# A change to a kernel

A Trainium2 kernel in raw Bass. Each change is traced through the code before it is run; then its result is given, and at the end why.

## The inputs

From the reference program:

~~~python
kernel_name = 'mk_gnn_preln_d4_gnn_r32_3cae65'
~~~

The reference program's inputs, by name, type and shape:

~~~text
x: float32 [3125, 128]
src: int32 [50000]
dst: int32 [50000]
edge_attr_64: float32 [50000, 64]
edge_weight: float32 [50000]
L0_gnn_fc_w: float32 [128, 128]
L0_gnn_fc_b: float32 [128]
L0_gnn_conv_w: float32 [2, 128, 128]
L0_gnn_conv_b: float32 [2, 128]
L0_gnn_bn_gamma: float32 [3, 128]
L0_gnn_bn_beta: float32 [3, 128]
L1_gnn_W_node: float32 [128, 128]
L1_gnn_W_edge: float32 [128, 64]
L1_gnn_a: float32 [4, 96]
L2_gnn_Wq: float32 [128, 128]
L2_gnn_bq: float32 [128]
L2_gnn_Wk: float32 [128, 128]
L2_gnn_bk: float32 [128]
L2_gnn_Wv: float32 [128, 128]
L2_gnn_bv: float32 [128]
L2_gnn_Wo: float32 [128, 128]
L2_gnn_bo: float32 [128]
L3_gnn_Wt: float32 [2, 128, 128]
L3_gnn_bt: float32 [2, 128]
L3_gnn_Wg: float32 [2, 128]
L3_gnn_bg: float32 [2]
~~~

## The kernel

This version passes the check below. Parts that the changes do not touch are left out, as marked.

~~~python
import concourse.bass as bass
from concourse import mybir
from contextlib import ExitStack
F32 = mybir.dt.float32
# ... lines 5 to 10 stand in the diff
P = 128
D = 128
N = 3125
E = 50000
NB = (N + P - 1) // P
NP = NB * P
TAIL = N - (NB - 1) * P
LANES = 125
COLS = E // LANES
BATCH = 16
BATCHES = COLS // BATCH
KEYS = 32
# ... lines 23 to 29 stand in the diff
ITERS = GROUPS // RING
LONG = 8
REC = 8
# ... lines 33 to 50 stand in the diff
PASSES = ["sum", "sum", "part", "part", "block", "block"]
HEADS = {2: 4, 3: H}
WIDTH = {0: D, 1: D, 2: D + 4, 3: 2 * D, 4: D, 5: D}
DEEP = 8
SW = {k: D + HEADS[k] for k in HEADS}
WW = {2: D + 8, 3: D + 2 * H + 1}
def groups_before(k, kinds):
# ... lines 58 to 67 stand in the diff
    yield 0
    with eng.Fori(1, n, 1) as i:
        yield i
def rounds(eng, n):
    yield 0
    with eng.Fori(1, n - 1, 1) as i:
        yield i
    yield n - 1
def eights(eng, peeled):
    for g in range(LONG * peeled):
        yield g, g % LONG, g // LONG
    with eng.Fori(peeled, GROUPS // LONG, 1) as i:
        for u in range(LONG):
            yield LONG * i + u, u, i
    for g in range(GROUPS // LONG * LONG, GROUPS):
# ... lines 83 to 94 stand in the diff
    return [(PACKS_A_GROUP * (g - FIRST_PACK) + r, r) for r in range(PACKS_A_GROUP if g >= FIRST_PACK else 0)]
def pairs(eng):
    for p in range(4):
        yield p, p, 0
    with eng.Fori(1, PAIRS // 4, 1) as i:
# ... lines 100 to 104 left out
    (step, count) = ap.ap[-1]
# ... lines 106 to 108 left out
def there(g, before=GROUPS):
    return not isinstance(g, int) or 0 <= g < before
def gnn_kernel(nc, x, src, dst, edge_attr, edge_weight, fc_w, fc_b, conv_w, conv_b, bn_gamma, bn_beta,
               W_node, W_edge, a_vec, Wq, bq, Wk, bk, Wv, bv, Wo, bo, Wt, bt, Wg, bg, out):
    ctx = ExitStack()
    with ctx:
        def sb(name, shape, dt=F32):
            return ctx.enter_context(nc.sbuf_tensor(name, shape, dt))
        def sem(name):
            return ctx.enter_context(nc.semaphore(name))
        rec_dram = nc.dram_tensor("rec_dram", (P * TILES + (P - LANES) * COLS, REC), F32).ap()
# ... lines 120 to 129 stand in the diff
        ident = sb("ident", [P, P])
        tri = sb("tri", [P, P])
# ... lines 132 to 134 left out
        pool2 = sb("pool2", [P, 13104])
        rows = pool2[:, 0:RING * G * D].rearrange("p (a t f) -> p a t f", a=RING, t=G)
        OH = pool2[:, RING * G * D:2 * RING * G * D].rearrange("p (a t n) -> p a t n", a=RING, t=G)
        FT = pool2[:, 13104 - NP:13104]
        arena = sb("arena", [P, 3 * NB * D + NB * 8 + 2 * TILES * H])
        big = arena[:, 0:3 * NB * D + NB * 8]
        ZT = big[:, 0:NP]
        HT = big[:, NP:2 * NP]
# ... lines 143 to 174 left out
        recS = sb("recS", [P, TILES, REC])
        S = arena[:, 3 * NB * D + NB * 8:3 * NB * D + NB * 8 + TILES * H]
        recU = S[:, :].rearrange("p (t r) -> p t r", r=REC)
        key = sb("key", [P, TILES])
        blk_i = sb("blk_i", [P, TILES], I32)
        MT = arena[:, 3 * NB * D + NB * 8 + TILES * H:3 * NB * D + NB * 8 + 2 * TILES * H]
# ... lines 181 to 194 left out
        tot = sb("tot", [P, NB])
        within = sb("within", [P, NB])
        of_block = sb("of_block", [P, 4])
        of_block_i = sb("of_block_i", [P, 1], I32)
        tcount = sb("tcount", [P, 4, NB])
# ... lines 200 to 231 left out
        last = sb("last", [P, TILES])
# ... lines 233 to 238 left out
        rtab = arena[:, DEEP * G * WIDTH[2]:DEEP * G * WIDTH[2] + (PAIRS + 1) * SLOTS * 4]
        def by_slot(ap):
            return ap.rearrange("p (h t) -> p t h", t=SLOTS)
        sg16 = sb("sg16", [P, 2, 2 * G, H])
        full = sb("full", [P, P])
# ... lines 244 to 249 stand in the diff
        COUNTED = G * (P + NB)
        counts = [pool2[0:LANES, COUNTED // 2 * i:COUNTED // 2 * (i + 1)].bitcast(BF16) for i in range(12)]
# ... lines 252 to 254 left out
        ohd = pool2[0:LANES, 0:COLS * KEYS // 2].bitcast(BF16).rearrange("p (c k) -> p c k", k=KEYS)
# ... lines 256 to 263 left out
        SMALL0 = 13104 - NP + 4 * COLS
# ... lines 265 to 267 left out
        looked = pool2[0:LANES, SMALL0 + 916:SMALL0 + 916 + BATCH]
        counted = [big[:, LOOK0 + 400 * i:LOOK0 + 400 * (i + 1)].rearrange("p (q j s) -> p q j s", q=4, j=4) for i in range(2)]
        quarter = pool2[:, SMALL0 + 1508:SMALL0 + 1512]
        identb = pool2[:, SMALL0 + 932:SMALL0 + 932 + P // 2].bitcast(BF16)
        same_key = pool2[:, SMALL0 + 996:SMALL0 + 996 + P]
# ... lines 273 to 304 stand in the diff
        rows8 = [rows[:, i] for i in range(RING)]
        rows8 += [ACC[:, G * D * i:G * D * (i + 1)].rearrange("p (t f) -> p t f", t=G) for i in range(3)]
# ... lines 307 to 330 left out
        s_pre = sem("s_pre")
# ... lines 332 to 389 left out
        s_itemrow = sem("s_itemrow")
        s_itemv = sem("s_itemv")
        s_itemp = sem("s_itemp")
        s_itemc = sem("s_itemc")
        s_kept_items = [sem(f"s_kept_items{i}") for i in range(PACKS_A_GROUP)]
        s_cast = sem("s_cast")
# ... lines 396 to 398 left out
        s_part = sem("s_part")
# ... lines 400 to 402 left out
        s_bite = s_dstb
# ... lines 404 to 441 left out
        s_dve = sem("s_dve")
# ... lines 443 to 481 left out
        def _(sp):
# ... lines 483 to 495 left out
            sp.dma_start(rec_rows, recS[:, :, :].rearrange("p t r -> p (t r)")).then_inc(s_recinit, 16)
# ... lines 497 to 505 left out
            for k, v in enumerate([bq, bk, bv]):
                sp.dma_start(bqkv[:, k, :], v.rearrange("(o f) -> o f", o=1).broadcast_to([P, D])).then_inc(s_load_w, 16)
            sp.dma_start(bgb[:, :], bg.rearrange("(o f) -> o f", o=1).broadcast_to([P, 2])).then_inc(s_load_w, 16)
            TABS = {0: TAB[:, :, 0:D], 1: TAB[:, :, 0:D], 2: TAB[:, :, 0:D + 4],
                    3: QKV[:, :, D:3 * D]}
            def store(to, of, landed, c, n):
                if n == 4:
                    sp.dma_start(to[c * 4 * P:(c + 1) * 4 * P, :].rearrange("(b p) f -> p b f", p=P), of[:, 4 * c:4 * c + 4, :]).then_inc(landed, 16)
                else:
# ... lines 515 to 525 stand in the diff
                store(tab_dram[0], TABS[0], s_stored[0], c, n)
            for r in range(3):
                sp.wait_ge(s_scat[r], 16 * G * ((COLS // G - 1 - r) // 3 + 1))
            sp.dma_start(recU[:, 0:EARLY, :].rearrange("p t r -> p (t r)"), rec_rows[:, 0:EARLY * REC]).then_inc(s_recf, 16)
            sp.dma_start(recU[:, EARLY:TILES, :].rearrange("p t r -> p (t r)"), rec_rows[:, EARLY * REC:TILES * REC]).then_inc(s_recl, 16)
            for k in range(1, 4):
                for c, n in T_CH:
                    if k == 3:
                        sp.wait_ge(s_kv, 2 * c + (n + 1) // 2)
                    else:
# ... lines 536 to 542 stand in the diff
                    sp.dma_start(tiles[0:3 * P, :].rearrange("(c p) e -> p c e", p=P), dTb[:, 0:3, :]).then_inc(s_dst, 16)
                    sp.dma_start(tiles[3 * P:TILES, :], dTb[0:TILES - 3 * P, 3, :]).then_inc(s_dst, 16)
                    sp.wait_ge(s_dst, 32)
                    for b in range(PACKS):
                        sp.wait_ge(s_itemc, C_PICKS + 2 * (b + 1))
                        sp.dma_start(items_dram[:, PACK * P * b:PACK * P * (b + 1)], packed[b % PACKS_A_GROUP]).then_inc(s_kept_items[b % PACKS_A_GROUP], 16)
                if k in HEADS:
                    n0 = groups_before(k, ("part",))
                    for g in range(GROUPS):
                        if n0 or g >= 4:
                            sp.wait_ge(s_sq, n0 + g - 3)
                        sp.dma_start(dstb[:, g % 4, :, :].rearrange("p t n -> p (t n)"),
                                     dst_dram[g:g + 1, :].broadcast_to([P, G * P])).then_inc(s_dstb[g % 4], 16)
            for b in range(PACKS_A_GROUP):
                sp.wait_ge(s_kept_items[b], 16 * ((PACKS - 1 - b) // PACKS_A_GROUP + 1))
# ... lines 558 to 568 stand in the diff
            sp.wait_ge(s_out, 16 * CHUNKS)
            for k in range(4):
                sp.wait_ge(s_stored[k], 16 * CHUNKS)
        @block.gpsimd
        def _(pool):
            nc.gpsimd.iota(iota_i[:, :], pattern=[[1, 512]], base=0, channel_multiplier=0).then_inc(s_iota, 1)
            nc.gpsimd.iota(lane_i[:, :], pattern=[[0, 1]], base=0, channel_multiplier=1).then_inc(s_iota, 1)
            nc.gpsimd.iota(key_i[:, :], pattern=[[1, P]], base=P, channel_multiplier=-1).then_inc(s_iota, 1)
            nc.gpsimd.memset(rec_all[:, :, :], 0.0).then_inc(s_recbase, 1)
            nc.gpsimd.memset(recS[:, :, :], 0.0).then_inc(s_recz, 1)
            pool.wait_ge(s_recz, 1)
            nc.gpsimd.memset(recS[:, :, R_DST], float(P)).then_inc(s_recdef, 1)
# ... lines 581 to 593 left out
            for k in range(4):
# ... lines 595 to 597 left out
                for g in range(GROUPS):
                    if k == 0 and g == EARLY // G:
                        pool.wait_ge(s_idx, 2)
                    if k in HEADS:
                        to, landed = wide[k][:, g % DEEP], s_slot[g % DEEP]
                        if g >= DEEP:
                            pool.wait_ge(s_msg, groups_before(k, ("part",)) + g - DEEP + 1)
                    elif k in IN_PSUM:
                        to, landed = rows8[g % LONG], s_slot[g % LONG]
                        if g >= LONG:
                            pool.wait_ge(s_part, groups_before(k, ("sum",)) + g - LONG + 1)
                    else:
                        to, landed = rows[:, g % RING], s_rows[g % RING]
# ... lines 611 to 617 left out
        def _(act):
            done = [0]
# ... lines 620 to 623 left out
            def link(ins):
                done[0] += 1
                ins.then_inc(s_act, 1)
                act.wait_ge(s_act, done[0])
# ... lines 628 to 644 left out
            def made(stage, bias=None):
                def work(c, n):
                    g = before(stage, c, MADE)
                    act.wait_ge(s_made, g + 1)
                    to, of = ZT[:, c * 512:c * 512 + n * P], made_bank(stage, c)[:, 0:n * P]
# ... lines 650 to 686 left out
            def pair_counts(c):
                act.wait_ge(s_both, c + 1)
                of = bank[4 + c % 4][:, :].rearrange("p (g k) -> p g k", k=P)
                for j in range(4):
                    lo, hi = KEYS * j, KEYS * (j + 1)
# ... lines 692 to 711 left out
            def sort_records():
                def keep(g, half):
                    act.wait_ge(s_sorted, g + 1)
                    act.sem_inc(s_gate, 1)
                    nc.scalar.activation(recS[:, bass.ds(G * g, G), :],
                                         bank[2][:, 0:G * REC].rearrange("p (t r) -> p t r", r=REC), ACT.Copy).then_inc(s_perm, 1)
# ... lines 718 to 732 left out
                act.wait_ge(s_perm, GROUPS)
                act.sem_inc(s_recs, 1)
            def item_tables():
                for c in range(4):
                    act.wait_ge(s_itemp, c + 3)
                    if c == 0:
                        act.wait_ge(s_itemv, V_TILES)
                    nc.scalar.activation(turned_fields[0:CHUNK_T, c].rearrange("p a e -> p (a e)"), bank[7][0:CHUNK_T, 0:3 * P], ACT.Copy).then_inc(s_itemc, 1)
# ... lines 741 to 748 stand in the diff
                        act.wait_ge(s_itemp, P_PICKS + 2 * b + part + 1)
                        if part == 0 and not peeled:
                            act.wait_ge(s_kept_items[slot], 16 * i)
                        nc.scalar.activation(packed[slot][:, 512 * part:512 * (part + 1)], bank[7][:, :], ACT.Copy).then_inc(s_itemc, 1)
# ... lines 753 to 767 left out
            def part_pass(k):
# ... lines 769 to 772 left out
                def transposed(g, half, slot, loads):
                    act.wait_ge(s_dstb[slot], loads)
# ... lines 775 to 802 left out
                def exponents(p):
# ... lines 804 to 809 left out
                    for half in range(2):
# ... lines 811 to 813 left out
                        to = weighed[k][:, half, :, :]
# ... lines 815 to 870 left out
                if k == 2:
                    act.wait_ge(s_kept, PAIRS)
                    for b0 in range(0, NB, G):
                        n = min(G, NB - b0)
                        _, lasts = nc.values_load_multi_w_load_instructions(
# ... lines 876 to 885 left out
            for layer in range(3):
# ... lines 887 to 896 left out
                for c, n in T_CH:
                    to = HT if layer == 0 else FT
# ... lines 899 to 915 left out
        def _(pe):
# ... lines 917 to 958 left out
            def back(stage):
                def work(c, n):
# ... lines 961 to 971 left out
                    of = HT if stage < 3 else ZT
# ... lines 973 to 1094 left out
            for b in range(BATCHES):
                places(b)
                if b + 1 < BATCHES:
                    turned_keys(b + 1)
# ... lines 1099 to 1111 stand in the diff
                    for step in range(4):
                        buf, kind = 4 * r + step, step % 2
# ... lines 1114 to 1139 left out
            def block_regs(g):
                _, vals = nc.values_load_multi_w_load_instructions(
# ... lines 1142 to 1163 left out
            def sum_pass(k):
                if k in IN_PSUM:
                    return long_pass(k)
                for i in steps(pe, ITERS):
                    for q in range(RING):
# ... lines 1169 to 1176 left out
                        last.then_inc(s_part, 1)
# ... lines 1178 to 1181 left out
            def turn_fields(c):
                pe.wait_ge(s_itemv, V_FIELDS)
                if c:
                    pe.wait_ge(s_itemc, c)
                else:
                    pe.wait_ge(s_etab, (PAIRS + 3) // 4)
                for a in range(3):
                    last = nc.tensor.matmul(bank[7][0:CHUNK_T, P * a:P * (1 + a)], fields[:, a, CHUNK_T * c:CHUNK_T * (c + 1)], identw,
                                            start=True, stop=True)
                last.then_inc(s_itemp, 1)
# ... lines 1192 to 1205 stand in the diff
                    pe.wait_ge(s_itemv, V_TILES + 2 * b + 2)
                pe.wait_ge(s_itemc, C_PICKS + 2 * b + part)
                for j in range(4):
                    lo, hi = P * (4 * part + j), P * (4 * part + j + 1)
                    last = nc.tensor.matmul(bank[7][:, P * j:P * (j + 1)], onehots[slot][0][:, lo:hi], onehots[slot][1][:, lo:hi],
                                            start=True, stop=True)
                last.then_inc(s_itemp, 1)
# ... lines 1213 to 1220 left out
            def long_pass(k):
                edge_columns()
                clear_sums(k)
                for g, slot, i in eights(pe, 2):
                    vals = block_regs(g)
                    pe.wait_ge(s_ohw, G * (GROUPS + g + 1))
                    pe.wait_ge(s_slot[slot], long_loads(slot, i))
# ... lines 1228 to 1237 left out
                    last.then_inc(s_part, 1)
# ... lines 1239 to 1250 left out
            def turn_sums(c, n):
                pe.wait_ge(s_weighted, before(7, c, SUMS) + 1)
                if c >= 2:
                    pe.wait_ge(s_nodes, c - 1)
# ... lines 1255 to 1278 stand in the diff
                n0 = groups_before(k, ("part",))
                p0 = n0 // 2
                ww = WW[k]
                def fetch(g, half):
                    vals = block_regs(g)
# ... lines 1284 to 1367 left out
        def _(dve):
            done = [0]
            asked = [0]
            v = nc.vector
            def link(ins):
                done[0] += 1
                ins.then_inc(s_dve, 1)
                dve.wait_ge(s_dve, done[0])
            def queued(ins):
                done[0] += 1
                ins.then_inc(s_dve, 1)
# ... lines 1379 to 1488 left out
            with dve.Fori(0, NB, 1) as b:
                v.scalar_tensor_tensor(tblk[:, :], iota[:, 0:TILES], tcount[:, 1, bass.ds(b, 1)], tblk[:, :],
                                       ALU.is_ge, ALU.add).then_inc(s_masked, 1)
# ... lines 1492 to 1497 left out
            link(v.tensor_scalar(mreset[:, 0:PAIRS * SLOTS].rearrange("p (a t) -> p a t", t=SLOTS)[:, :, 1:SLOTS],
                                 key[:, :].rearrange("p (a t) -> p a t", t=2 * G), -BIG, None, ALU.mult))
            link(v.tensor_scalar(stat[:, 0, :], tcount[:, 1, :], -1.0, 0.0, ALU.add, ALU.max))
            link(v.tensor_copy(tlast_i[:, :], stat[:, 0, :]))
            link(v.tensor_single_scalar(tlast_i[:, :], tlast_i[:, :], 4, ALU.arith_shift_right))
# ... lines 1503 to 1552 stand in the diff
            for i in rounds(dve, COLS // G // 10):
                for r in range(5):
                    if there(i - 1):
                        dve.wait_ge(s_hmm, 5 * i + r - 4)
                    for both in range(2):
                        g = 10 * i + 2 * r + both
                        for kind, (blk, loc) in enumerate(((e_blk[:, :], rec[:, :, R_DST]), (e_sblk[:, :], e_sloc[:, :]))):
                            buf = 4 * r + 2 * both + kind
                            v.tensor_tensor(ohlo[buf], counting.unsqueeze(1).to_broadcast([LANES, G, P]),
                                            loc[:, bass.ds(G * g, G)].unsqueeze(2).to_broadcast([LANES, G, P]), ALU.is_equal).then_inc(s_hoh, 1)
                            v.tensor_tensor(ohhi[buf], counting[:, 0:NB].unsqueeze(1).to_broadcast([LANES, G, NB]),
                                            blk[:, bass.ds(G * g, G)].unsqueeze(2).to_broadcast([LANES, G, NB]), ALU.is_equal).then_inc(s_hoh, 1)
# ... lines 1565 to 1579 left out
            def norm_stats(c, n, half=HALF):
                for b in range(4 * c, 4 * c + n):
                    queued(v.bn_stats(lnst[:, b, :], X[:, b, :]))
                dve.wait_ge(s_dve, done[0])
# ... lines 1584 to 1609 left out
            def add_to_x(stage):
                def work(c, n):
                    of = turned_back(stage, c, n)
# ... lines 1613 to 1626 left out
            def table_by_degree(stage):
                def work(c, n):
                    of = turned_back(stage, c, n)
# ... lines 1630 to 1640 left out
            def head_table(c, n):
                of = turned_back(3, c, n)
# ... lines 1643 to 1652 left out
            def gated_table(stage):
                def work(c, n):
                    of = turned_back(stage, c, n)
# ... lines 1656 to 1681 left out
            def block_regs(g, n=G):
                _, vals = nc.values_load_multi_w_load_instructions(
# ... lines 1684 to 1708 left out
            def edge_columns():
# ... lines 1710 to 1716 left out
                dve.wait_ge(s_dve, done[0])
# ... lines 1718 to 1728 left out
            def item_fields():
# ... lines 1730 to 1733 left out
                link(v.tensor_single_scalar(field_i, src_i, P - 1, ALU.bitwise_and))
                link(v.tensor_copy(fields[:, 0, :], field_i))
                link(v.tensor_single_scalar(field_i, src_i, 7, ALU.arith_shift_right))
                link(v.tensor_copy(fields[:, 1, :], field_i))
                link(v.tensor_scalar(fields[:, 1, :], fields[:, 1, :], float(P), None, ALU.mult))
# ... lines 1739 to 1744 stand in the diff
                                    ALU.add, ALU.is_equal).then_inc(s_itemv, 1)
            def item_onehots(b, slot):
                dve.wait_ge(s_itemp, P_PICKS + 2 * (b - 3) + 2)
                for e in range(2):
                    v.tensor_tensor(onehots[slot][e].rearrange("p (w n a) -> p w n a", w=PACK, a=2),
                                    iotab.rearrange("p (n a) -> p n a", a=2).unsqueeze(1).to_broadcast([P, PACK, P // 2, 2]),
                                    ends[e][:, bass.ds(PACK * b, PACK), :].unsqueeze(2).to_broadcast([P, PACK, P // 2, 2]),
                                    ALU.is_equal).then_inc(s_itemv, 1)
            def long_pass(k):
                parts = groups_before(k, ("sum",))
                def prepare(g, slot):
                    if there(g - LONG):
                        dve.wait_ge(s_part, parts + g - LONG + 1)
                    for j in range(G):
                        one = recS[:, bass.ds(G * g + j, 1), :].rearrange("p t r -> p (t r)")
                        v.tensor_scalar(OH8[slot][:, j, :], iota[:, 0:P], one[:, R_DST:R_DST + 1], one[:, R_W:R_W + 1],
                                        ALU.is_equal, ALU.mult).then_inc(s_ohw, 1)
                dve.wait_ge(s_dve, done[0])
                dve.sem_inc(s_free, 1)
                for g, slot, i in eights(dve, 2):
                    early = isinstance(g, int) and g < FIRST_PACK
                    if early:
# ... lines 1767 to 1769 left out
                        elif g == 1:
                            edge_columns()
                        elif g == 2:
# ... lines 1773 to 1780 stand in the diff
                            dve.wait_ge(s_itemc, C_PICKS)
                    elif there(g + 1):
                        prepare(g + 1, (slot + 1) % LONG)
                    for b, at in packs(g, slot, i):
                        if there(b, PACKS):
                            item_onehots(b, at)
                dve.wait_ge(s_dst, 32)
                for b in range(PACKS_A_GROUP):
# ... lines 1789 to 1803 stand in the diff
                def prepare(g, q):
                    if there(g - RING):
                        dve.wait_ge(s_part, g - RING + 1)
                    for j in range(G):
                        one = recU[:, bass.ds(G * g + j, 1), :].rearrange("p t r -> p (t r)")
                        v.tensor_scalar(OH[:, q % RING, j, :], iota_p, one[:, R_DST:R_DST + 1], one[:, R_W:R_W + 1],
                                        ALU.is_equal, ALU.mult).then_inc(s_ohw, 1)
# ... lines 1811 to 1825 left out
                for i in rounds(dve, ITERS):
                    for q in range(RING):
                        g = RING * i + q
                        vals = block_regs(g)
# ... lines 1830 to 1846 left out
            def part_pass(k):
# ... lines 1848 to 1852 left out
                def score_rows(p, i, u, half):
                    g = 2 * p + half
                    slot = 2 * u + half
# ... lines 1856 to 1898 left out
                def below_maximum(p, sl):
# ... lines 1900 to 1904 left out
                    found = bank[3][:, 0:P].rearrange("p (t h) -> p t h", h=H)[:, :, 0:heads]
                    v.tensor_tensor(sm16[:, :, 0:heads], sg16[:, sl, :, 0:heads], found, ALU.subtract).then_inc(s_sub, 1)
                def marked_maxima(p):
                    found = bank[3][:, 0:P].rearrange("p (t h) -> p t h", h=H)[:, :, 0:heads]
# ... lines 1909 to 1919 left out
                def reference_tops(p, which):
                    n = p0 + p
                    size = SLOTS * heads
                    found = sums[k][:, which, :, sw:sw + heads]
# ... lines 1924 to 2205 left out
~~~

## The check

Each version is built for the chip and then run in the instruction-level simulator with its race detector on. The run must end, and the outputs must be finite and agree with the reference within bounds. A version can fail by a data race, a semaphore race, a deadlock, NaN or inf, wrong values, a read of memory that it has not written, or a refusal by the build. The simulator fills memory that was never written with NaN and refuses most reads of bytes that still belong to an earlier tile.

## Change 1, to the kernel above

~~~diff
--- before.py
+++ after.py
@@ -5,6 +5,7 @@
 BF16 = mybir.dt.bfloat16
 I32 = mybir.dt.int32
 U32 = mybir.dt.uint32
+U8 = mybir.dt.uint8
 ALU = mybir.AluOpType
 ACT = mybir.ActivationFunctionType
 AX = mybir.AxisListType.X
@@ -23,7 +24,12 @@
 EARLY = 64
 TILES = (E // P + NB + 15) // 16 * 16
 G = 8
+FIRSTS = 640
+PACK = 8
 PAIRS = TILES // (2 * G)
+ITEMS = FIRSTS + TILES
+PACKS = ITEMS // PACK
+CHUNK_T = TILES // 4
 GROUPS = TILES // G
 SLOTS = 2 * G + 1
 RING = 4
@@ -33,18 +39,14 @@
 R_SRC, R_DST, R_W, R_E = 0, 1, 2, 4
 H = 8
 AW = D + H
-ITEMS = 1024
-PACK = 8
-PACKS = ITEMS // PACK
 PACKS_A_GROUP = 3
-FIRST_PACK = 9
-BITE = 8
-BITES = ITEMS // BITE
-CHUNK_T = TILES // 4
+FIRST_PACK = 8
+HELD = 6
 V_FIELDS, V_TILES = 3, 7
 P_FIELDS, P_PICKS = 6, 10
 C_FIELDS, C_PICKS = 4, 8
-ROWS_THERE = 65
+ROWS_THERE = 96
+FAR = 4096.0
 BIG = 1.0e30
 EPS = 1e-5
 F_MAX = 3.4028234e38
@@ -58,10 +60,10 @@
     return sum(GROUPS for q in PASSES[:k] if q in kinds)
 def deep_rows(k, g):
     return 16 * G * (sum((GROUPS - 1 - g % DEEP) // DEEP + 1 for q in range(1, k)) + 1)
-def bite_loads(k, i):
-    return row_loads(4, -4) + 16 * (BITES // LONG * (k - 4) + i + 1)
+def bite_loads(m):
+    return row_loads(4, -4) + 32 * (m // (2 * 4) + 1)
 def parts_before(k):
-    return groups_before(min(k, 4), ("sum",)) + BITES * max(k - 4, 0)
+    return groups_before(min(k, 4), ("sum",)) + (PACKS + 1) * max(k - 4, 0)
 def row_loads(k, g):
     return 16 * (GROUPS // 4 * sum(1 for q in PASSES[:k] if q == "part") + g // 4 + 1)
 def steps(eng, n):
@@ -83,12 +85,12 @@
         yield g, g % LONG, g // LONG
 def long_loads(slot, i):
     return 16 * G * (i + 1)
-def bites(eng):
-    for u in range(LONG):
-        yield u, u, 0
-    with eng.Fori(1, BITES // LONG, 1) as i:
-        for u in range(LONG):
-            yield LONG * i + u, u, i
+def bites(k):
+    firsts = FIRSTS // PACK
+    order = []
+    for q in range(GROUPS):
+        order += list(range(firsts * q // GROUPS, firsts * (q + 1) // GROUPS)) + [firsts + q]
+    return enumerate(order, PACKS * (k - 4))
 def packs(g, u, i):
     if not isinstance(g, int):
         return [(PACKS_A_GROUP * (LONG * i + u - FIRST_PACK) + r, r) for r in range(PACKS_A_GROUP)]
@@ -120,10 +122,10 @@
         rec_rows = rec_dram[0:P * TILES, :].rearrange("(p t) r -> p (t r)", p=P)
         dst_dram = nc.dram_tensor("dst_dram", (GROUPS, G * P), BF16).ap()
         tab_dram = [nc.dram_tensor(f"tab{k}_dram", (N, WIDTH[k]), F32).ap() for k in range(4)]
-        items_dram = nc.dram_tensor("items_dram", (P, ITEMS * P), BF16).ap()
-        tile_dram = nc.dram_tensor("tile_dram", (1, ITEMS), F32).ap()
-        behind_dram = nc.dram_tensor("behind_dram", (1, ITEMS), BF16).ap()
-        where_dram = nc.dram_tensor("where_dram", (1, 2 * ITEMS), I32).ap()
+        items_dram = nc.dram_tensor("items_dram", (P, ITEMS * P), U8).ap()
+        tile_dram = nc.dram_tensor("tile_dram", (1, FIRSTS), F32).ap()
+        behind_dram = nc.dram_tensor("behind_dram", (1, FIRSTS), BF16).ap()
+        where_dram = nc.dram_tensor("where_dram", (1, 2 * TILES), I32).ap()
         lane_i = sb("lane_i", [P, 1], I32)
         iota = sb("iota", [P, 512])
         lane = sb("lane", [P, 1])
@@ -244,6 +246,7 @@
         fwd = sb("fwd", [P, P])
         sm = sb("sm", [P, G, H])
         sm16 = sb("sm16", [P, 2 * G, H])
+        later_behind = sb("later_behind", [P, TILES], BF16)
         identw = fwd[:, 0:P // 2].bitcast(BF16)
         iotab = fwd[:, P // 2:P].bitcast(BF16)
         onesw = full[:, 0:P // 2].bitcast(BF16)
@@ -273,32 +276,33 @@
         same_before = pool2[:, SMALL0 + 1124:SMALL0 + 1124 + P]
         key_before = pool2[:, SMALL0 + 1252:SMALL0 + 1252 + P]
         key_i = pool2[:, SMALL0 + 1380:SMALL0 + 1380 + P].bitcast(I32)
-        reached = pool2[:, 0:7 * ITEMS // 2].bitcast(BF16).rearrange("p (i w) -> p i w", i=7)
-        item_tile = pool2[0:1, 7344:7344 + ITEMS]
-        item_behind = pool2[0:3, 7344 + ITEMS:7344 + 3 * ITEMS // 2].bitcast(BF16)
-        item_where = pool2[0:3, 7344 + 3 * ITEMS // 2:7344 + 5 * ITEMS // 2].bitcast(I32)
+        within_tile = pool2[:, 0:7 * TILES // 2].bitcast(BF16).rearrange("p (i t) -> p i t", i=7)
+        begun = pool2[:, 7 * TILES // 2:14 * TILES // 2].bitcast(BF16).rearrange("p (i t) -> p i t", i=7)
+        tile_start = pool2[:, 7 * TILES:8 * TILES]
+        first_tile = pool2[0:NB, 7344:7344 + NB]
+        first_behind = pool2[0:NB, 7370:7383].bitcast(BF16)[:, 0:NB]
+        pad_tile = pool2[0:1, 7384:7384 + FIRSTS - NB * NB]
+        pad_behind = pool2[0:1, 7400:7408].bitcast(BF16)[:, 0:FIRSTS - NB * NB]
+        later_block = pool2[0:1, 7408:7408 + TILES].bitcast(I32)
         bucket4 = pool2[:, SMALL0:SMALL0 + 4 * 28].rearrange("p (a s) -> p a s", a=4)
         span = pool2[:, SMALL0 + 112:SMALL0 + 162].rearrange("p (a s) -> p a s", a=2)
-        span_i = pool2[:, SMALL0 + 162:SMALL0 + 212].bitcast(I32).rearrange("p (a s) -> p a s", a=2)
-        count = pool2[:, SMALL0 + 212:SMALL0 + 237]
-        running = pool2[:, SMALL0 + 237:SMALL0 + 262]
+        span_i = pool2[:, SMALL0 + 162:SMALL0 + 187].bitcast(I32)
         full_ = pool2[:, SMALL0 + 262:SMALL0 + 287]
-        dlane = pool2[:, SMALL0 + 287:SMALL0 + 289]
-        dlane_i = pool2[:, SMALL0 + 289:SMALL0 + 290].bitcast(I32)
-        quart = pool2[:, SMALL0 + 290:SMALL0 + 318].rearrange("p (a i) -> p a i", a=4)
-        weigh3 = pool2[:, SMALL0 + 318:SMALL0 + 340].bitcast(BF16)[:, 0:21].rearrange("p (i a) -> p i a", a=3)
-        chosen = ZT[:, 0:4 * ITEMS // 2].bitcast(BF16).rearrange("p (c w) -> p c w", c=4)
-        tile_of = ZT[:, 2 * ITEMS:3 * ITEMS]
-        turned_fields = ZT[:, 2 * ITEMS:2 * ITEMS + 6 * P].bitcast(BF16).rearrange("p (c a e) -> p c a e", c=4, a=3)
-        fields = MT[:, 1280:1280 + 3 * TILES // 2].bitcast(BF16).rearrange("p (a t) -> p a t", a=3)
-        field_i = MT[:, 1280 + 3 * TILES // 2:1280 + 5 * TILES // 2].bitcast(I32)
-        ends = [MT[:, 1280 + ITEMS * i:1280 + ITEMS * (i + 1)].bitcast(BF16).rearrange("p (w a) -> p w a", a=2) for i in range(2)]
-        behind_row = pool2[0:1, 9216:9216 + ITEMS // 2].bitcast(BF16)
+        none_ = pool2[:, SMALL0 + 287:SMALL0 + 287 + NB]
+        quart = pool2[:, SMALL0 + 320:SMALL0 + 348].rearrange("p (a i) -> p a i", a=4)
+        weigh2 = pool2[:, SMALL0 + 348:SMALL0 + 356].bitcast(BF16)[:, 0:14].rearrange("p (i a) -> p i a", a=2)
+        chosen = ZT[:, 0:4 * FIRSTS // 2].bitcast(BF16).rearrange("p (c w) -> p c w", c=4)
+        tile_of = ZT[:, 2048:2048 + FIRSTS]
+        turned_fields = ZT[:, 2048:2048 + 6 * P].bitcast(BF16).rearrange("p (c a e) -> p c a e", c=4, a=3)
+        fields = MT[:, 1216:1216 + 3 * TILES // 2].bitcast(BF16).rearrange("p (a t) -> p a t", a=3)
+        field_i = MT[:, 1216 + 3 * TILES // 2:1216 + 5 * TILES // 2].bitcast(I32)
+        ends = [MT[:, 1216 + ITEMS * i:1216 + ITEMS * (i + 1)].bitcast(BF16).rearrange("p (w a) -> p w a", a=2) for i in range(2)]
+        behind_row = pool2[0:1, 9216:9216 + FIRSTS // 2].bitcast(BF16)
         onehots = [[ZT[:, PACK * P * b + PACK * P // 2 * e:PACK * P * b + PACK * P // 2 * (e + 1)].bitcast(BF16) for e in range(2)] for b in range(PACKS_A_GROUP)]
-        packed = [FT[:, PACK * P // 2 * b:PACK * P // 2 * (b + 1)].bitcast(BF16) for b in range(PACKS_A_GROUP)]
-        bite16 = [pool2[:, BITE * P // 2 * b:BITE * P // 2 * (b + 1)].bitcast(BF16) for b in range(LONG)]
-        bite32 = [pool2[:, BITE * P * b:BITE * P * (b + 1)] for b in range(4, 8)]
-        where = MT[0:1, 0:2 * ITEMS].bitcast(I32)
+        packed = [FT[:, PACK * P // 4 * b:PACK * P // 4 * (b + 1)].bitcast(U8) for b in range(PACKS_A_GROUP)]
+        bite8 = [pool2[:, PACK * P // 4 * b:PACK * P // 4 * (b + 1)].bitcast(U8) for b in range(LONG)]
+        bite32 = [pool2[:, 2048 + PACK * P * b:2048 + PACK * P * (b + 1)] for b in range(HELD)]
+        where = MT[0:1, 0:2 * TILES].bitcast(I32)
         newblk = sb("newblk", [P, 2, SLOTS * H + 1])
         psum = ctx.enter_context(nc.psum_tensor("psum", [P, 4096], F32))
         bank = [psum[:, 512 * i:512 * (i + 1)] for i in range(8)]
@@ -515,11 +519,13 @@
                     sp.dma_start(to[c * 4 * P:N, :], of[0:TAIL, 4 * c, :]).then_inc(landed, 16)
             assert T_CH[-1] == (CHUNKS - 1, 1)
             sp.wait_ge(s_itemv, 2)
-            sp.dma_start(tile_dram, item_tile).then_inc(s_itemrow, 16)
-            sp.dma_start(behind_dram, item_behind[1:2, :]).then_inc(s_itemrow, 16)
-            for a in range(2):
-                sp.dma_start(where_dram.rearrange("o (n a w) -> o n a w", a=2, w=BITE)[:, :, a, :],
-                             item_where[1 + a:2 + a, :].rearrange("o (n w) -> o n w", w=BITE)).then_inc(s_itemrow, 16)
+            sp.dma_start(tile_dram[:, 0:NB * NB].rearrange("o (d s) -> (o d) s", s=NB), first_tile).then_inc(s_itemrow, 16)
+            sp.dma_start(tile_dram[:, NB * NB:FIRSTS], pad_tile).then_inc(s_itemrow, 16)
+            sp.dma_start(behind_dram[:, 0:NB * NB].rearrange("o (d s) -> (o d) s", s=NB), first_behind).then_inc(s_itemrow, 16)
+            sp.dma_start(behind_dram[:, NB * NB:FIRSTS], pad_behind).then_inc(s_itemrow, 16)
+            for a, of in enumerate((later_block, blk_i[0:1, :])):
+                sp.dma_start(where_dram.rearrange("o (n a w) -> o n a w", a=2, w=G)[:, :, a, :],
+                             of.rearrange("o (n w) -> o n w", w=G)).then_inc(s_itemrow, 16)
             sp.wait_ge(s_itemrow, ROWS_THERE)
             for c, n in T_CH:
                 sp.wait_ge(s_table, c + 1)
@@ -536,7 +542,7 @@
                         sp.wait_ge(s_table, CHUNKS * (k if k < 3 else k - 1) + c + 1)
                     store(tab_dram[k], TABS[k], s_stored[k], c, n)
                 if k == 1:
-                    sp.dma_start(tile_of, tile_dram.broadcast_to([P, ITEMS])).then_inc(s_itemrow, 16)
+                    sp.dma_start(tile_of, tile_dram.broadcast_to([P, FIRSTS])).then_inc(s_itemrow, 16)
                     sp.dma_start(behind_row, behind_dram).then_inc(s_itemrow, 16)
                     sp.wait_ge(s_dTc, 1)
                     tiles = dst_dram.rearrange("g (t e) -> (g t) e", e=P)
@@ -558,11 +564,10 @@
             sp.wait_ge(s_turned, CHUNKS * TURNED[5] + 1)
             sp.dma_start(where, where_dram).then_inc(s_itemrow, 16)
             for k in (4, 5):
-                for n in range(0, BITES, 2):
-                    if k == 5 or n >= LONG:
-                        sp.wait_ge(s_cast, BITES * (k - 4) + n + 2 - LONG)
-                    at = n % LONG * BITE * P // 2
-                    sp.dma_start(pool2[:, at:at + BITE * P].bitcast(BF16), items_dram[:, BITE * P * n:BITE * P * (n + 2)]).then_inc(s_bite[n // 2 % 4], 16)
+                for m, b in bites(k):
+                    if m >= LONG:
+                        sp.wait_ge(s_cast, m + 1 - LONG)
+                    sp.dma_start(bite8[m % LONG], items_dram[:, PACK * P * b:PACK * P * (b + 1)]).then_inc(s_bite[m // 2 % 4], 16)
             for c, n in T_CH:
                 sp.wait_ge(s_table, CHUNKS * (len(PASSES) - 1) + c + 1)
                 store(out, X, s_out, c, n)
@@ -741,8 +746,9 @@
                 for w in range(2):
                     for e in range(2):
                         act.wait_ge(s_itemp, P_FIELDS + 2 * w + e + 1)
-                        nc.scalar.activation(ends[e][:, 512 * w:512 * (w + 1), :],
-                                             bank[7][:, :].unsqueeze(2).to_broadcast([P, 512, 2]), ACT.Copy).then_inc(s_itemc, 1)
+                        lo, hi = 512 * w, min(512 * (w + 1), FIRSTS)
+                        nc.scalar.activation(ends[e][:, lo:hi, :], bank[7][:, 0:hi - lo].unsqueeze(2).to_broadcast([P, hi - lo, 2]),
+                                             ACT.Copy).then_inc(s_itemc, 1)
             def item_counts():
                 def keep(b, slot, i, peeled):
                     for part in range(2):
@@ -1099,13 +1105,11 @@
                 if b + 2 < BATCHES:
                     edge_features(b + 2)
             edge_products(COLS // G - 1, 1)
-            pe.wait_ge(s_itemrow, 1)
-            nc.tensor.matmul(bank[7][:, 510:511], key_before, running[:, NB - 1:NB], start=True, stop=True).then_inc(s_pre, 1)
             pe.wait_ge(s_itemv, 1)
-            for h in range(2):
+            for a, to in enumerate((bank[5][:, 0:TILES], bank[7][0:1, 0:TILES])):
                 for i in range(7):
-                    last = nc.tensor.matmul(bank[5 + 2 * h][0:3, 0:ITEMS // 2], weigh3[:, i, :], reached[:, i, ITEMS // 2 * h:ITEMS // 2 * (h + 1)],
-                                            start=(i == 0), stop=(i == 6))
+                    weights = weigh2[:, i, 0:1].to_broadcast([P, P]) if a == 0 else weigh2[:, i, 1:2]
+                    last = nc.tensor.matmul(to, weights, within_tile[:, i, :], start=(i == 0), stop=(i == 6))
                 last.then_inc(s_itemp, 1)
             for i in rounds(pe, COLS // G // 10):
                 for r in range(5):
@@ -1192,14 +1196,15 @@
             def pick_ends(w):
                 pe.wait_ge(s_itemv, V_TILES)
                 pe.wait_ge(s_itemrow, ROWS_THERE + 32)
+                lo, hi = 512 * w, min(512 * (w + 1), FIRSTS)
                 for e in range(2):
                     pe.wait_ge(s_itemc, C_FIELDS + 2 * w + e)
                     for c in range(4):
                         for a in ((0, 1) if e == 0 else (2,)):
-                            last = nc.tensor.matmul(bank[7][:, :], turned_fields[0:CHUNK_T, c, a, :], chosen[0:CHUNK_T, c, 512 * w:512 * (w + 1)],
+                            last = nc.tensor.matmul(bank[7][:, 0:hi - lo], turned_fields[0:CHUNK_T, c, a, :], chosen[0:CHUNK_T, c, lo:hi],
                                                     start=(c == 0 and a != 1), stop=(e == 1 and c == 3))
                     if e == 0:
-                        last = nc.tensor.matmul(bank[7][:, :], onesw[0:1, :], behind_row[:, 512 * w:512 * (w + 1)], start=False, stop=True)
+                        last = nc.tensor.matmul(bank[7][:, 0:hi - lo], onesw[0:1, :], behind_row[:, lo:hi], start=False, stop=True)
                     last.then_inc(s_itemp, 1)
             def pack_items(b, slot, part):
                 if part == 0:
@@ -1255,24 +1260,28 @@
                 for q in range(n):
                     last = nc.tensor.transpose(bank[(7, 0)[c % 2]][:, q * P:(q + 1) * P], acc3[:, 4 * c + q, 0:D], ident[:, :])
                 last.then_inc(s_itemp, 1)
-            def item_regs(n):
+            def item_regs(q):
                 _, vals = nc.values_load_multi_w_load_instructions(
-                    where[0:1, bass.ds(2 * BITE * n, 2 * BITE)], engines=[pe.engine], min_val=0, max_val=NB - 1,
+                    where[0:1, 2 * G * q:2 * G * (q + 1)], engines=[pe.engine], min_val=0, max_val=NB - 1,
                     skip_runtime_bounds_check_because="the table holds block numbers of at most NB - 1")
                 return vals
             def block_pass(k):
                 table = big[:, 2 * NP:2 * NP + NB * AW]
+                firsts = FIRSTS // PACK
                 clear_sums(k)
                 pe.wait_ge(s_itemrow, ROWS_THERE + 48)
                 pe.wait_ge(s_table, CHUNKS * k)
-                for n, slot, i in bites(pe):
-                    vals = item_regs(n)
-                    pe.wait_ge(s_cast, BITES * (k - 4) + n + 1)
-                    for j in range(BITE):
-                        item = bite32[slot % 4][:, P * j:P * (j + 1)]
-                        of = table[:, bass.ds(vals[j] * AW, D)]
-                        last = nc.tensor.matmul(psum[:, bass.ds(vals[BITE + j] * P, P)], item, of,
-                                                start=False, stop=False)
+                for m, b in bites(k):
+                    vals = item_regs(b - firsts) if b >= firsts else None
+                    pe.wait_ge(s_cast, m + 1)
+                    for j in range(PACK):
+                        item, w = bite32[m % HELD][:, P * j:P * (j + 1)], PACK * b + j
+                        if vals:
+                            last = nc.tensor.matmul(psum[:, bass.ds(vals[G + j] * P, P)], item, table[:, bass.ds(vals[j] * AW, D)],
+                                                    start=False, stop=False)
+                        elif j == 0 or w < NB * NB:
+                            d, of = min(w, NB * NB - 1) // NB, min(w, NB * NB - 1) % NB
+                            last = nc.tensor.matmul(psum[:, d * P:(d + 1) * P], item, table[:, of * AW:of * AW + D], start=False, stop=False)
                     last.then_inc(s_part, 1)
                 close_sums().then_inc(s_part, 1)
             def part_pass(k):
@@ -1503,50 +1512,39 @@
             link(v.tensor_copy(stat[:, 1, :], tlast_i[:, :]))
             link(v.tensor_scalar(stat[:, 1, :], stat[:, 1, :], float(4 * SLOTS - 2 * G), 1.0, ALU.mult, ALU.add))
             link(v.tensor_tensor(tlast_i[:, :], stat[:, 0, :], stat[:, 1, :], ALU.add))
-            link(v.memset(bucket4, 0.0))
-            link(v.tensor_tensor_scan(span[:, 0, :], tcount[:, 3, :], tot[:, :], 0.0, ALU.add, ALU.add))
-            link(v.tensor_scalar(span[:, 1, :], span[:, 0, :], of_block[:, 2:3], None, ALU.add))
-            link(v.scalar_tensor_tensor(span[:, 0, :], span[:, 1, :], 1.0, tot[:, :], ALU.add, ALU.subtract))
-            link(v.tensor_copy(span_i, span))
+            link(v.memset(bucket4, BIG))
+            link(v.tensor_tensor_scan(span[:, 1, :], tcount[:, 3, :], tot[:, :], 0.0, ALU.add, ALU.add))
+            link(v.tensor_scalar(span[:, 1, :], span[:, 1, :], of_block[:, 2:3], 1.0, ALU.add, ALU.add))
+            link(v.tensor_tensor(span[:, 0, :], span[:, 1, :], tot[:, :], ALU.subtract))
+            link(v.tensor_scalar(full_, tot[:, :], 0.0, None, ALU.is_gt))
+            link(v.tensor_copy(span_i, span[:, 0, :]))
             link(v.tensor_single_scalar(span_i, span_i, 7, ALU.arith_shift_right))
-            link(v.tensor_copy(span, span_i))
-            link(v.tensor_scalar(full_, tot[:, :], 0.0, None, ALU.is_gt))
-            link(v.tensor_tensor(count, span[:, 1, :], span[:, 0, :], ALU.subtract))
-            link(v.scalar_tensor_tensor(count, count, 1.0, full_, ALU.add, ALU.mult))
-            link(v.tensor_tensor_scan(running, tcount[:, 3, :], count, 0.0, ALU.add, ALU.add))
-            dve.sem_inc(s_itemrow, 1)
-            link(v.tensor_scalar(of_block[:, 3:4], of_block[:, 2:3], 1.0 / P, 1.0 / P, ALU.mult, ALU.add))
-            link(v.tensor_tensor(of_block[:, 3:4], of_block[:, 3:4], of_block[:, 1:2], ALU.add))
-            link(v.tensor_tensor(bucket4[:, 1, 0:NB - 1], span[:, 0, 1:NB], span[:, 0, 0:NB - 1], ALU.subtract))
-            link(v.tensor_tensor(bucket4[:, 1, NB - 1:NB], of_block[:, 3:4], span[:, 0, NB - 1:NB], ALU.subtract))
-            link(v.tensor_tensor(bucket4[:, 1, 0:NB], bucket4[:, 1, 0:NB], count, ALU.subtract))
-            link(v.tensor_single_scalar(dlane_i, lane_i[:, :], KEYS - 1, ALU.bitwise_and))
-            link(v.tensor_copy(dlane[:, 0:1], dlane_i))
-            link(v.tensor_scalar(dlane[:, 1:2], dlane[:, 0:1], float(NB), None, ALU.is_lt))
-            link(v.memset(bucket4[:, 2, 0:NB - 1], 1.0))
-            link(v.tensor_scalar(bucket4[:, 2, NB - 1:NB], dlane[:, 0:1], float(NB - 1), float(NB), ALU.is_equal, ALU.mult))
-            link(v.tensor_scalar(bucket4[:, 2, NB - 1:NB], bucket4[:, 2, NB - 1:NB], float(1 - NB), None, ALU.add))
-            link(v.memset(bucket4[:, 3, NB - 1:NB], 1.0))
-            link(v.tensor_scalar(bucket4[:, 1:4, :], bucket4[:, 1:4, :], dlane[:, 1:2], None, ALU.mult))
-            dve.wait_ge(s_pre, 4)
-            link(v.tensor_scalar(bucket4[:, 0, 0:NB], running, bank[7][:, 510:511], None, ALU.add))
+            link(v.tensor_copy(none_, span_i))
+            link(v.scalar_tensor_tensor(none_, none_, 1.0, full_, ALU.add, ALU.mult))
+            link(v.tensor_scalar(first_tile, none_[0:NB, :], -1.0, None, ALU.add))
+            link(v.tensor_scalar(none_, full_, -1.0, -FAR, ALU.add, ALU.mult))
+            link(v.scalar_tensor_tensor(first_behind, iota[0:NB, 0:NB], -float(P), none_[0:NB, :], ALU.mult, ALU.subtract))
+            link(v.memset(pad_tile, -1.0))
+            link(v.memset(pad_behind, -FAR))
+            for a in range(2):
+                link(v.scalar_tensor_tensor(bucket4[:, a, 0:NB], none_, FAR, span[:, a, :], ALU.mult, ALU.add))
+            link(v.tensor_scalar(bucket4[:, 2, :], iota[:, 0:28], -float(P), FAR, ALU.mult, ALU.add))
+            link(v.tensor_copy(bucket4[:, 3, :], iota[:, 0:28]))
             by_lane = bucket4.rearrange("p a (i j) -> p a i j", j=4)
             for j in range(4):
                 link(v.tensor_copy(quart[KEYS * j:KEYS * (j + 1), :, :], by_lane[KEYS * j:KEYS * (j + 1), :, :, j]))
-            link(v.tensor_copy(weigh3, quart[:, 1:4, :].rearrange("p a i -> p i a")))
-            for h in range(2):
-                for i in range(7):
-                    queued(v.tensor_scalar(reached[:, i, ITEMS // 2 * h:ITEMS // 2 * (h + 1)], iota[:, 0:ITEMS // 2], float(ITEMS // 2 * h),
-                                           quart[:, 0, i:i + 1], ALU.add, ALU.is_ge))
+            link(v.tensor_copy(weigh2, quart[:, 2:4, :].rearrange("p a i -> p i a")))
+            link(v.tensor_scalar(tile_start, iota[:, 0:TILES], float(P), None, ALU.mult))
+            for i in range(7):
+                queued(v.tensor_scalar(begun[:, i, :], tile_start, quart[:, 0, i:i + 1], None, ALU.is_gt))
+            for i in range(7):
+                dve.wait_ge(s_dve, done[0] - 6)
+                queued(v.scalar_tensor_tensor(within_tile[:, i, :], tile_start, quart[:, 1, i:i + 1], begun[:, i, :], ALU.is_lt, ALU.mult))
             dve.wait_ge(s_dve, done[0])
             dve.sem_inc(s_itemv, 1)
-            for h in range(2):
-                lo, hi = ITEMS // 2 * h, ITEMS // 2 * (h + 1)
-                found = bank[5 + 2 * h]
-                dve.wait_ge(s_itemp, h + 1)
-                link(v.scalar_tensor_tensor(item_tile[:, lo:hi], iota[0:1, 0:ITEMS // 2], float(lo), found[0:1, 0:ITEMS // 2], ALU.add, ALU.add))
-                link(v.tensor_scalar(item_behind[:, lo:hi], found[0:3, 0:ITEMS // 2], -float(P), None, ALU.mult))
-                link(v.tensor_scalar(item_where[:, lo:hi], found[0:3, 0:ITEMS // 2], float(NB - 1), None, ALU.min))
+            dve.wait_ge(s_itemp, 2)
+            link(v.tensor_scalar(later_behind[:, :], bank[5][:, 0:TILES], -FAR, None, ALU.add))
+            link(v.tensor_copy(later_block, bank[7][0:1, 0:TILES]))
             dve.sem_inc(s_itemv, 1)
             counting = bank[5][0:LANES, 0:P]
             link(v.tensor_copy(counting, iota[0:LANES, 0:P]))
@@ -1739,6 +1737,9 @@
                 link(v.tensor_copy(fields[:, 2, :], recS[:, :, R_DST]))
                 dve.sem_inc(s_itemv, 1)
             def item_tiles():
+                link(v.tensor_tensor(ends[0][:, FIRSTS:ITEMS, :], recS[:, :, R_SRC].unsqueeze(2).to_broadcast([P, TILES, 2]),
+                                     later_behind[:, :].unsqueeze(2).to_broadcast([P, TILES, 2]), ALU.add))
+                link(v.tensor_copy(ends[1][:, FIRSTS:ITEMS, :], recS[:, :, R_DST].unsqueeze(2).to_broadcast([P, TILES, 2])))
                 dve.wait_ge(s_itemrow, ROWS_THERE + 32)
                 for c in range(4):
                     v.tensor_scalar(chosen[0:CHUNK_T, c, :], tile_of[0:CHUNK_T, :], -float(CHUNK_T * c), lane[0:CHUNK_T, 0:1],
@@ -1773,8 +1774,8 @@
                             edge_lasts()
                             item_fields()
                             item_tiles()
-                        elif 4 <= g < 4 + (PAIRS + 7) // 8:
-                            for c in range(2 * g - 8, min(2 * g - 6, (PAIRS + 3) // 4)):
+                        elif 3 <= g < 3 + (PAIRS + 7) // 8:
+                            for c in range(2 * g - 6, min(2 * g - 4, (PAIRS + 3) // 4)):
                                 edge_steps(c)
                         elif g == FIRST_PACK - 1:
                             prepare(g + 1, (slot + 1) % LONG)
@@ -1789,15 +1790,15 @@
                     dve.wait_ge(s_kept_items[b], 16 * ((PACKS - 1 - b) // PACKS_A_GROUP + 1))
                 dve.wait_ge(s_part, parts + GROUPS)
             def block_pass(k):
-                parts = parts_before(k) + k - 4
+                parts = parts_before(k)
                 dve.wait_ge(s_dve, done[0])
                 dve.sem_inc(s_free, 1)
-                for n, slot, i in bites(dve):
-                    dve.wait_ge(s_bite[slot // 2], bite_loads(k, i))
-                    if k == 5 or there(n - 4):
-                        dve.wait_ge(s_part, parts + n - 3 if there(n - 4) else parts + n - 4)
-                    v.tensor_copy(bite32[slot % 4], bite16[slot]).then_inc(s_cast, 1)
-                dve.wait_ge(s_part, parts + BITES + 1)
+                for m, _ in bites(k):
+                    dve.wait_ge(s_bite[m // 2 % 4], bite_loads(m))
+                    if m >= HELD:
+                        dve.wait_ge(s_part, parts + m - PACKS * (k - 4) - HELD + (1 if m - PACKS * (k - 4) >= HELD else 0))
+                    v.tensor_copy(bite32[m % HELD], bite8[m % LONG]).then_inc(s_cast, 1)
+                dve.wait_ge(s_part, parts + PACKS + 1)
             def sum_pass(k, weighted):
                 if k in IN_PSUM:
                     return long_pass(k)
~~~

### Trace

1. Inventory, in diff order.
   - The constants: FIRSTS=640, ITEMS=1056, PACKS=132, FIRST_PACK=8, HELD=6, ROWS_THERE=96, FAR=4096.
   - `bite_loads`, `parts_before` and `bites` are rewritten.
   - The DRAM tables are resized, and items become U8.
   - `later_behind` is a new SBUF tensor.
   - The views in pool2, ZT, MT and FT move.
   - SP has six row DMAs and single-pack item loads.
   - ACT and PE picks stop at 640.
   - PE loses the `key_before` matmul on s_pre and writes bank 5 and bank 7 from `within_tile`.
   - `item_regs` and `block_pass` are static in Python.
   - DVE bucket arithmetic is rewritten, `item_tiles` fills the later ends, edge steps start at g=3, and the casts use six slots.

2. Sizes. NB=25, TILES=416, GROUPS=52, PAIRS=26, CHUNK_T=104. Packs run for groups 8 to 51, 44*3=132, equal to PACKS. In the loop g reaches 47, b=119, so `there(b, PACKS)` being true for register b is harmless. The last peeled group 51 gives b=129..131.

3. Does the new item list cover every record once? `span[:,1]` is scan + of_block + 1. The old code used `span+1-tot` as the first position, so the new pair is start and exclusive end. A first item takes tile start>>7. A later item exists for tile t where start < 128t < end. A bucket beginning exactly at 128t has only its first item there; one crossing it has a later item. At most one bucket straddles each boundary. Coverage is exact.

4. Empty buckets. `none_` becomes (full-1)*(-4096) = 4096. The start becomes 16.7M plus the span, above 53120, so `begun` is 0. `first_tile` is (t+1)*0-1 = -1, and `first_behind` is -128s-4096, no lower than -7168 = -56*128, exact in bf16. Columns 25 to 27 of bucket4 stay BIG in rows 0 and 1. Is the removed mask for lanes 25..31 of each 32 needed? 125*400 = 50000 is exactly E and dst blocks end at 24, so those counts should be zero and `full_` masks them.

5. Weights. 4096-128s is 128*(32-s), exact in bf16. The PE sum minus FAR gives -128s, or -4096 where no bucket straddles. Then R_SRC + later_behind is 0..127 only for that source block; sources below 3125 minus 4096 stay negative. bf16 rounding outside the range does not bring a value into 0..127. `later_block` is s, or 0 with a zero item.

6. The pads 625..639. The tile is -1, so the picked dst is 0, but end 0 is -4096 and the one-hot is empty. Pack 79 issues only j=0, clamped to d=24, of=24, with a zero item; pack 78 issues w=624. So `last` always exists.

7. Ordering of the new DVE ops. `begun` queues 7; at i=0 the wait is base+1, at i=6 base+7. Each `within_tile[i]` sees `begun[i]`. `link` guards `tile_start`. s_itemv=1 comes after the full wait, PE increments s_itemp twice, and DVE waits for 2 before it reads banks 5 and 7 and before ohlo overwrites pool2.

8. Small views. `within_tile` ends at 1456, `begun` at 2912, `tile_start` at 3328. `first_tile` is 7344..7369, `first_behind` 7370..7383, the pads 7384..7399 and 7400..7408, `later_block` 7408..7824. None overlap, and counts end at 612*12=7344. In SMALL0, none_ 287..312, quart 320..348 and weigh2 348..356 are disjoint.

9. The removed `dve.wait_ge(s_pre, 4)`. It also held DVE behind the last `edge_products`. DVE can now write pool2[0:3328] while that work runs. Does `edge_products` read there? Its body and its buffers are left out. `ohd` (0..6400) would be read by PE's `pair_counts` and `turned_keys`, whose results were presumably consumed earlier. Open, undecidable from the printed lines. PE itself writes banks 5 and 7 no earlier than before.

10. s_itemrow. Four tile/behind DMAs plus two `where` DMAs give 96 = ROWS_THERE. DVE's +1 and PE's wait for 1 are both gone. The next two reach 128, `where` 144, matching +32 and +48. SP waits 96 before it reads the tables back. `blk_i[0:1]` as dst block has its writer in hidden lines; it is not a new buffer.

11. ZT and MT. `chosen` is 0..1280, `tile_of` 2048..2688, `turned_fields` 2048..2816; ACT waits V_TILES before overwriting `tile_of`. `ends` are 1216..2272 and 2272..3328, exactly TILES*H. The later part of ends[0], 1856..2272, lies on `field_i` (1840..2672), whose last use DVE has linked; `fields` ends at 1840, so PE's reads are untouched. ACT writes 1216..1856 only after s_itemp passes P_FIELDS, when the turning is done. Other users of MT[1216:1280] are not shown.

12. One-hot slots overlap `chosen` and `turned_fields`. At g=7 DVE waits `s_itemc >= C_PICKS` = 8, which means all picks were copied. g=3..6 gives c = 0..6, the seven steps `turn_fields(0)` wants in s_etab. `prepare(8)` needs group 0's s_part and precedes the s_itemc wait, so PE can proceed. Lines 1767 to 1769 are hidden; they must prepare groups up to 7.

13. U8 items. A count in a tile is at most 128, so it fits. `packed` is 256 words = 1024 bytes, and 512 per part fits. Kept counts are 16*44 per slot. ACT reads PSUM and writes SBUF, so the narrow PSUM write rule is not involved.

14. `bites`: 80 firsts and 52 laters make 132, m up to 263. `row_loads(4,-4)` is 16*26=416. For m=0 the wait is 448: both loads 0 and 1. The Trainium skill's DMA page warns of two DMAs sharing a semaphore; here the wait asks for both in full, and load 8 needs s_cast 1, after DVE passed that wait. At m=7 load 7 needs nothing; load 15 needs cast 8. The last, m=263, waits 416+32*33. DMA m+1 needs cast m-6, so no cycle.

15. Slots. bite8 is 0..2048, bite32 2048..8192. m=6 waits parts+1, that is, item 0 multiplied. In k=5, parts is 104+133; n=0 waits parts-6, which is item 126 of pass 4, the holder of slot 126%6=0 = 132%6. n=6 waits parts+1. The final wait is parts+133, PE's 132 plus the close.

16. `item_regs` is unrolled 104 times with 16 registers. `block_regs` was already unrolled 28 times for 8 each, so allocation cannot be cumulative. The stationary operand with step 0 is within the column steps the skill's TensorE page gives for fast weight load. `later_behind` adds 832 bytes; the full total cannot be formed.

17. Weighing. Arithmetic, counts and slot reuse close. The riskiest access is DVE's write to pool2[0:3328] without s_pre; no printed line shows a PE reader beyond `pair_counts` and `turned_keys`, and the PE read of `within_tile` itself is closed by `dve.wait_ge(s_itemp, 2)` before reuse. The forecast is a pass, with a race over hidden readers as the remaining risk.

Verdict before the run: it passes the check (chance of passing: 75 in 100).

### Result

The version passed the check. It also gave the right result on a Trainium2 chip.

## Why change 1 passed

A near version failed with a data race:

~~~text
RaceCondition: Single-core race (core 0)
READ(arena) without proper synchronization with prior op WRITE(arena) which is DVE instruction #2209, but this READ is only synchronized with DVE instructions through #2200.
Prior Instruction I-44759 : DVE TensorTensor wait:S[s_itemp]>=6 out=[dt.bfloat16@arena_set:[[32912, 128], [1, 1024]]] in=[dt.bfloat16@fwd_set+128:[[256, 128], [0, 8], [1, 128]], dt.bfloat16@arena_set+28688:[[32912, 128], [2, 8], [0, 64], [1, 2]]] op=AluOpType.is_equal  update:S[s_itemv]++1
[cut]
~~~

From that version to this one (the hunks that bear on the fault; 5 others are left out):

~~~diff
--- before.py
+++ after.py
@@ -1777,6 +1775,6 @@
                             item_fields()
                             item_tiles()
-                        elif 4 <= g < 4 + (PAIRS + 7) // 8:
-                            for c in range(2 * g - 8, min(2 * g - 6, (PAIRS + 3) // 4)):
+                        elif 3 <= g < 3 + (PAIRS + 7) // 8:
+                            for c in range(2 * g - 6, min(2 * g - 4, (PAIRS + 3) // 4)):
                                 edge_steps(c)
                         elif g == FIRST_PACK - 1:
~~~

The easiest place to break was the move of `FIRST_PACK` from 9 to 8. `long_pass` is an `elif` chain, and the `edge_steps` branch stands before `elif g == FIRST_PACK - 1`. With PAIRS=26, (26+7)//8 is 4, so the near version's `4 <= g < 4 + (PAIRS + 7) // 8` takes g=4..7 and swallows g=7. `dve.wait_ge(s_itemc, C_PICKS)` and `prepare(8)` then never run. At g=8 `item_onehots(0, 0)` waits only s_itemp >= 10-6+2 = 6, before any pick.

The message shows that instruction: `is_equal`, wait 6, output 1024 bf16 at arena offset 0 (ZT, slot 0), input at 28688 = 2*(13128+1216), which is `ends[0]`. The reader is unnamed. Likely it is a `pick_ends` matmul on `chosen`, which lies in ZT[0:1280].

This version takes `3 <= g < 3 + ...`, so g=3..6 cover chunks 0..6 and g=7 reaches the wait for 8, after all four pick copies. The kernel before the change had the range 4..7 too, but `FIRST_PACK - 1` was 8 there. The rule comes from the code: the first matching branch wins, and its wait guards ZT reuse. The missing `prepare(8)` would also leave s_ohw eight short (not run).

The trace in hindsight. The forecast was right. Step 12 decided it: g=3..6 for the edge steps, g=7 for `s_itemc >= C_PICKS`. One false step, 11: "`field_i` (1840..2672)". The view is 1216+624 to 1216+1040, so 1840..2256; the overlap with 1856..2272 stands, and the linked DVE order still covers it. Step 17 picked the dropped s_pre wait as riskiest, while the near failure lay at g=7. The pass shows that no race was reported for the open doubt of step 9; the hidden readers remain unseen. Steps 9, 11 and 12 rested partly on left-out lines, and step 16 argued register use from existing unrolling.

To carry over. When a constant in an `elif` chain moves, list which branch each trip takes and check that the trip holding a wait is not taken by an earlier range. Then check that this wait still comes before the first write that reuses the guarded buffer.
